# Adaptive layer norm, mLSTM mixing and top-two expert feed-forward block

A Trainium2 kernel in raw Bass, and a series of changes to it. Each change is traced through the code, then its result is given.

The kernel pipelines the batch rows over five engine queues. Each turn `body(b, ...)` runs the expert feed-forward of row b, ends the mixing part of row b + 1 and starts row b + 2, in steps `t` from `LAG` to `N + LAG - 1`. The PE fills eight PSUM banks, Scalar and Vector evacuate them, Pool takes normalisation arithmetic and part of the `hg_lo` work, and SP moves rows in and out. Expert products are split into high and low parts, with `hid`, `hg`, `hg_hi` and `hg_lo` kept in four rotating slots. Nothing is ordered automatically: counting semaphores, awaited at values such as `b * N + t`, carry every dependency between engines.

## The inputs

The reference program's inputs, by name, type and shape:

~~~text
L0_attn_x: float32 [8, 512, 128]
L0_attn_norm_w: float32 [128]
L0_attn_Wq: float32 [64, 128]
L0_attn_Wk: float32 [64, 128]
L0_attn_Wv: float32 [64, 128]
L0_attn_wi_w: float32 [1, 128]
L0_attn_wi_b: float32 [1]
L0_attn_wf_w: float32 [1, 128]
L0_attn_wf_b: float32 [1]
L0_attn_Wo: float32 [64, 128]
L0_attn_bo: float32 [64]
L0_attn_Wout: float32 [128, 64]
L0_ffn_Wr: float32 [128, 8]
L0_ffn_br: float32 [8]
L0_ffn_W1: float32 [8, 128, 256]
L0_ffn_b1: float32 [8, 256]
L0_ffn_W2: float32 [8, 256, 128]
L0_ffn_b2: float32 [8, 128]
L0_c: float32 [8, 128]
L0_wmod: float32 [128, 768]
~~~

## The kernel

This version passes the check below. Parts that the changes do not touch are left out, as marked.

~~~python
import concourse.bass as bass
from concourse import mybir
from contextlib import ExitStack
def adaln_mlstm_moe_kernel(
    nc: bass.Bass,
    x_in: bass.AP,
    norm_w: bass.AP,
    Wq: bass.AP,
    Wk: bass.AP,
    Wv: bass.AP,
    wi_w: bass.AP,
    wi_b: bass.AP,
    wf_w: bass.AP,
    wf_b: bass.AP,
    Wo: bass.AP,
    bo: bass.AP,
    Wout: bass.AP,
    Wr: bass.AP,
    br: bass.AP,
    W1: bass.AP,
    b1: bass.AP,
    W2: bass.AP,
# ... lines 23 to 26 left out
):
# ... lines 28 to 30 left out
    ALU = mybir.AluOpType
    ACT = mybir.ActivationFunctionType
    P = 128
    B, T, D = x_in.shape
    DH = Wq.shape[0]
    E = Wr.shape[1]
    FF = W1.shape[2]
    NT = T // P
    NU = FF // P
    N = E * NU
    LAG = 3
    NMOD = wmod.shape[1] // D
    LN_EPS, RMS_EPS = 1e-5, 1e-6
    SCALE = float(DH) ** -0.5
    FAR = 1e30
    NZ = DH + 2
    NVO = NZ + DH
    NS = DH + 1
    LO = 32
    GK = LO + E
    R_C, R_B1, R_WI, R_WF, R_NORM, R_END = 0, B, B + E * NU, B + E * NU + 1, B + E * NU + 2, B + E * NU + 3
    WIDTH = [T - P * j for j in range(NT)]
    START = [sum(WIDTH[:j]) for j in range(NT)]
    NW = sum(WIDTH)
    CONSTS = 8 + E
    POOL_STEPS = (1, 8, 9, 10, 11, 12, 13, 14, 15)
    LAST_STEPS = (1, 4, 6, 8, 10, 12)
    ctx = ExitStack()
    with ctx:
        def sb(name, shape, dt=fp32):
            return ctx.enter_context(nc.sbuf_tensor(name, shape, dt))
        def sem(name):
            return ctx.enter_context(nc.semaphore(name))
        ident = sb("ident", [P, P])
        ones = sb("ones", [P, P])
        tri = sb("tri", [P, P])
        far = sb("far", [P, P])
        mean_col = sb("mean_col", [P, 1])
        neg_row = sb("neg_row", [1, T])
# ... lines 70 to 75 left out
        wout_raw = sb("wout_raw", [D, DH])
        wmod_sb = sb("wmod_sb", [D, NMOD * D])
        w1_raw = sb("w1_raw", [D, E, FF])
        w2_raw = sb("w2_raw", [P, E, NU, D])
# ... lines 80 to 84 left out
        cols = sb("cols", [P, R_END])
        silu_c = sb("silu_c", [P, B])
        tanh_c = sb("tanh_c", [P, B])
        mods = sb("mods", [P, NMOD, B])
# ... lines 89 to 151 left out
        bank = [ctx.enter_context(nc.psum_tensor(f"bank{k}", [P, 512], fp32)) for k in range(8)]
# ... lines 153 to 170 left out
        s_tanhc = sem("s_tanhc")
        s_silu = sem("s_silu")
        s_mod = sem("s_mod")
        s_proj = sem("s_proj")
        s_dve0 = sem("s_dve0")
# ... lines 176 to 183 left out
        s_b2l = sem("s_b2l")
        s_whi = sem("s_whi")
        s_wlo = sem("s_wlo")
        s_st = [sem(f"s_st{k}") for k in range(2)]
        s_mv = [sem(f"s_mv{k}") for k in range(2)]
        s_ve = [sem(f"s_ve{k}") for k in range(2)]
        s_rs = [sem(f"s_rs{k}") for k in range(2)]
        s_xc = [sem(f"s_xc{k}") for k in range(2)]
        s_xn = [sem(f"s_xn{k}") for k in range(2)]
        s_xT = sem("s_xT")
        s_hT = sem("s_hT")
        s_sq = sem("s_sq")
        s_hga = sem("s_hga")
        s_qk = sem("s_qk")
        s_qkT = sem("s_qkT")
        s_kqlo = sem("s_kqlo")
        s_qz = sem("s_qz")
        s_ms = sem("s_ms")
        s_mse = sem("s_mse")
        s_rms = sem("s_rms")
        s_rms2 = sem("s_rms2")
        s_vz = sem("s_vz")
        s_z = sem("s_z")
        s_zp = sem("s_zp")
        s_v = sem("s_v")
# ... lines 209 to 249 left out
        s_hghi = sem("s_hghi")
        s_lo_dve = sem("s_lo_dve")
        s_lo_pool = sem("s_lo_pool")
        s_dn = sem("s_dn")
        s_ysb = sem("s_ysb")
# ... lines 255 to 257 left out
        def vzo(j, start, stop):
            o = j % 2 * NVO
            return (bA, bB)[j // 2][:, o + start:o + stop]
        block = ctx.enter_context(nc.Block())
        x_v = x_in.rearrange("b (j p) d -> b p j d", p=P)
        out_v = out.rearrange("b (j p) d -> b p j d", p=P)
        def row(ap, b):
            return ap[:, bass.ds(b * T, T)]
        def bcast(ap, n):
            return ap.unsqueeze(2).to_broadcast([ap.shape[0], ap.shape[1], n])
        def wait_apart(eng, of, value):
            value = eng.to_reg(value)
            eng.wait_ge(s_const, CONSTS)
            eng.wait_ge(of, value)
        def pool_steps(live):
            return POOL_STEPS if live(N) else LAST_STEPS
        def los(n, by_pool, steps=POOL_STEPS):
            return sum(1 for m in range(n + 1) if (m % N in steps) == by_pool)
        def last_turns(body):
            body(B - 3, True, True, False, lambda n: True)
            body(B - 2, True, False, False, lambda n: True)
            body(B - 1, False, False, False, lambda n: n < N)
        @block.sync
        def _(sp):
            def load_x(b, n, of):
                sp.dma_start(x_all[:, b * T:(b + n) * T].rearrange("p (j d) -> p j d", j=n * NT),
                             x_v[b:b + n].rearrange("b p j d -> p b j d").rearrange("p b j d -> p (b j) d")).then_inc(of, 16)
            sp.dma_start(small_rows[R_C:R_C + B, :], c_in).then_inc(s_small, 16)
            sp.dma_start(small_rows[R_B1:R_WI, :], b1.rearrange("e (u f) -> (e u) f", f=P)).then_inc(s_small, 16)
            sp.dma_start(small_rows[R_WI:R_WF, :], wi_w).then_inc(s_small, 16)
            load_x(0, 1, s_x0)
            sp.dma_start(wout_raw[:, :], Wout).then_inc(s_wqko, 16)
            sp.dma_start(wmod_sb[:, :], wmod).then_inc(s_wmod, 16)
            load_x(1, 1, s_x_row1)
            sp.dma_start(wr_sb[:, :], Wr).then_inc(s_bc, 16)
            sp.dma_start(zb_bc[:, 0:1], wi_b.partition_broadcast(P)).then_inc(s_bc, 16)
            sp.dma_start(zb_bc[:, 1:2], wf_b.partition_broadcast(P)).then_inc(s_bc, 16)
            sp.dma_start(bo_bc[:, :], bo.partition_broadcast(P)).then_inc(s_bc, 16)
            sp.dma_start(br_bc[:, :], br.partition_broadcast(P)).then_inc(s_bc, 16)
            sp.dma_start(w1_raw[:, :, :], W1.rearrange("e h f -> h e f")).then_inc(s_w1, 16)
            sp.dma_start(w2_raw[:, :, :, :].rearrange("f e u h -> f (e u) h"),
                         W2.rearrange("e (u f) h -> f (e u) h", f=P)).then_inc(s_w2, 16)
            sp.dma_start(b2_raw[0:E, :], b2).then_inc(s_b2, 16)
            sp.dma_start(b2_raw[LO:LO + E, :], b2).then_inc(s_b2, 16)
            load_x(2, B - 2, s_x_rest)
            with sp.Fori(0, B) as b:
                sp.wait_ge(s_o, b + 1)
                sp.dma_start(out_v[bass.ds(b, 1)].rearrange("b p j d -> p (b j) d"),
                             row(x_all, b).rearrange("p (j d) -> p j d", j=NT)).then_inc(s_out, 16)
            sp.wait_ge(s_out, 16 * B)
        @block.gpsimd
        def _(pool):
            g = nc.gpsimd
            pool.dma_start(vo_raw[0:DH, :], Wv).then_inc(s_wvo, 16)
            pool.dma_start(vo_raw[DH:2 * DH, :], Wo).then_inc(s_wvo, 16)
            g.memset(ident[:, :], 0.0).then_inc(s_pool, 1)
            g.memset(tri[:, :], 1.0).then_inc(s_pool, 1)
            g.memset(far[:, :], 0.0).then_inc(s_pool, 1)
            g.memset(minus_half[:, :], -0.5).then_inc(s_const, 1)
            g.memset(qz[0:DH, :].bitcast(fp32), 0.0).then_inc(s_const, 1)
            pool.wait_ge(s_pool, 3)
            g.affine_select(out=ident[:, :], in_=ident[:, :], compare_op=ALU.not_equal, fill=1.0, base=0,
                            pattern=[[-1, P]], channel_multiplier=1).then_inc(s_const, 1)
            g.memset(ones[:, :], 1.0).then_inc(s_const, 1)
            g.memset(mean_col[:, :], 1.0 / D).then_inc(s_const, 1)
            g.memset(neg_row[:, :], -3e38).then_inc(s_const, 1)
            for e in range(E):
                g.memset(iota_e[:, e:e + 1], float(e)).then_inc(s_const, 1)
            g.affine_select(out=tri[:, :], in_=tri[:, :], compare_op=ALU.is_ge, fill=0.0, base=0,
                            pattern=[[1, P]], channel_multiplier=-1).then_inc(s_const, 1)
            g.affine_select(out=far[:, :], in_=far[:, :], compare_op=ALU.is_ge, fill=FAR, base=0,
                            pattern=[[1, P]], channel_multiplier=-1).then_inc(s_const, 1)
            pool.wait_ge(s_const, CONSTS)
            def norm(k, b, first=False):
                wait_apart(pool, s_mv[k], b + 1)
                g.tensor_scalar(var_eps[k][:, :], mv[k][:, :, 1], LN_EPS, None, ALU.add).then_inc(s_ve[k], 1)
                if k == 0 and not first:
                    wait_apart(pool, s_xT, b)
                g.tensor_tensor(xn[k][:, :, :], row(x_all, b).rearrange("p (j d) -> p j d", j=NT),
                                bcast(mv[k][:, :, 0], D), ALU.subtract).then_inc(s_xc[k], 1)
                pool.wait_ge(s_ve[k], b + 1)
                g.tensor_tensor(rstd[k][:, :], var_eps[k][:, :], minus_half[:, :], ALU.pow).then_inc(s_rs[k], 1)
                pool.wait_ge(s_xc[k], b + 1)
                wait_apart(pool, s_rs[k], b + 1)
                g.tensor_tensor(xn[k][:, :, :], xn[k][:, :, :], bcast(rstd[k][:, :], D), ALU.mult).then_inc(s_xn[k], 1)
            def body(b, end, start, ahead, live):
                m1, m2 = b + 1, b + 2
                for t in range(LAG, N + LAG):
                    if t == 7 and end:
                        norm(1, m1)
                    if t == 8 and start:
                        pool.wait_ge(s_mse, m2 + 1)
                        g.tensor_tensor(rms[:, :], ms_eps[:, :], minus_half[:, :], ALU.pow).then_inc(s_rms, 1)
                    if t == 5 and ahead:
                        norm(0, b + 3)
                    if t == 10 and end:
                        pool.wait_ge(s_h2, m1 + 1)
                        pool.wait_ge(s_h2hi, m1 + 1)
                        g.tensor_tensor(row(h2_lo, m1), h2T[:, :], row(h2_hi, m1).bitcast(fp32), ALU.subtract).then_inc(s_h2lo, 1)
                    if live(t - 1) and (t - 1) % N in pool_steps(live):
                        k = (t - 1) % 4
                        pool.wait_ge(s_hghi, b * N + t)
                        g.tensor_tensor(hg_lo[k][:, :], hg[k][:, :], hg_hi[k][:, :].bitcast(fp32), ALU.subtract).then_inc(s_lo_pool, 1)
            norm(0, 0, first=True)
            g.memset(sel, 0.0).then_inc(s_sel0, 1)
            pool.wait_ge(s_sel0, 1)
            g.affine_select(out=sel, in_=sel, compare_op=ALU.not_equal, fill=1.0, base=0,
                            pattern=[[-1, E], [0, P]], channel_multiplier=1).then_inc(s_sel0, 1)
            pool.wait_ge(s_sel0, 2)
            g.affine_select(out=sel, in_=sel, compare_op=ALU.not_equal, fill=1.0, base=-LO,
                            pattern=[[-1, E], [0, P]], channel_multiplier=1).then_inc(s_sel0, 1)
            body(-2, False, True, True, lambda n: False)
            g.memset(gateT[:, :].bitcast(fp32), 0.0).then_inc(s_sel, 1)
            pool.wait_ge(s_whi, 1)
# ... lines 372 to 379 left out
        def _(act):
# ... lines 381 to 385 left out
            act.wait_ge(s_cols, 1)
            a.activation(tanh_c[:, :], cols[:, R_C:R_C + B], ACT.Tanh, scale=0.5).then_inc(s_tanhc, 1)
            act.wait_ge(s_mods, 1)
            act.wait_ge(s_dve0, 3)
            def weights(p, j):
                last = a.activation(ew[:, START[j]:START[j] + P], mb[:, j, :], ACT.Exp, bias=a_col[:, j:j + 1], scale=-1.0)
                if j < NT - 1:
                    last = a.activation(ew[:, START[j] + P:START[j] + WIDTH[j]], bB[:, P * (j + 1):T],
                                        ACT.Exp, bias=a_col[:, j:j + 1], scale=-1.0)
                last.then_inc(s_E, 1)
            def body(b, end, start, ahead, live, weights_hi=False):
                m1, m2 = b + 1, b + 2
                for t in range(LAG, N + LAG):
                    if live(t):
                        n = t % N
                        act.wait_ge(s_up, b * N + (t + 1))
                        a.activation(hid[n % 4][:, :], up_bank[n % 2][:, :], ACT.Relu,
                                     bias=cols[:, R_B1 + n:R_B1 + n + 1]).then_inc(s_hid, 1)
                    if t == 10 and end:
                        a.activation(row(h2_hi, m1), bC[:, :], ACT.Identity, bias=mods[:, 3, bass.ds(m1, 1)],
                                     scale=mods[:, 4, bass.ds(m1, 1)]).then_inc(s_h2hi, 1)
                    if t == N - 1 and end:
                        act.wait_ge(s_gT, m1 + 1)
                        a.activation(row(gateT, m1)[0:E, :], gate_bank[0][0:E, :], ACT.Copy).then_inc(s_ghi, 1)
                    if t == 7 and start:
                        act.wait_ge(s_qk, m2 + 1)
                        a.activation(kk[DH:2 * DH, :], bB[DH:2 * DH, :], ACT.Copy)
                        a.activation(qq[0:DH, :], bB[0:DH, :], ACT.Copy).then_inc(s_qkT, 1)
                    if live(t - 1):
                        k = (t - 1) % 4
                        act.wait_ge(s_hg, b * N + t)
                        a.activation(hg_hi[k][:, :], hg[k][:, :], ACT.Copy).then_inc(s_hghi, 1)
                    if weights_hi and t == 7:
                        act.wait_ge(s_w1, 16)
                        a.activation(w1_hi[:, :, :], w1_raw[:, :, :], ACT.Copy).then_inc(s_whi, 1)
                        act.wait_ge(s_w2, 16)
                        a.activation(w2_hi[:, :, :, :], w2_raw[:, :, :, :], ACT.Copy).then_inc(s_whi, 1)
                    if t == 4 and end:
                        act.wait_ge(s_hhT, m1 + 1)
                        a.activation(hhT[:, :], bB[0:DH, :], ACT.Copy).then_inc(s_hhc, 1)
                    if t == 5 and start:
                        act.wait_ge(s_xT, m2 + 1)
                        a.activation(hT[:, :], bA[:, :], ACT.Identity, bias=mods[:, 0, bass.ds(m2, 1)],
                                     scale=mods[:, 1, bass.ds(m2, 1)]).then_inc(s_hT, 1)
                    if t == 6 and start:
                        a.activation(sq[:, :], bA[:, :], ACT.Square, bias=mods[:, 0, bass.ds(m2, 1)],
                                     scale=mods[:, 1, bass.ds(m2, 1)]).then_inc(s_sq, 1)
                    if t == 8 and start:
                        a.activation(h_ga[:, :], hT[:, :], ACT.Copy, scale=mods[:, 2, bass.ds(m2, 1)]).then_inc(s_hga, 1)
                    if t == 9 and end:
                        act.wait_ge(s_x2T, m1 + 1)
                        a.activation(h2T[:, :], bC[:, :], ACT.Identity, bias=mods[:, 3, bass.ds(m1, 1)],
                                     scale=mods[:, 4, bass.ds(m1, 1)]).then_inc(s_h2, 1)
                    if t == 10 and start:
                        act.wait_ge(s_zo, m2 + 1)
                        a.activation(th[:, :, :], zo[:, :, :], ACT.Tanh, scale=0.5).then_inc(s_th, 1)
                    if t == 12 and end:
                        act.wait_ge(s_td, m1 + 1)
                        a.activation(top_e2[:, :], top_d[:, :], ACT.Exp).then_inc(s_te, 1)
                    if start and t in (14, 15, 16):
                        if t == 14:
                            act.wait_ge(s_mask, m2 + 1)
                        if t == 16:
                            weights(m2, 3)
                        weights(m2, t - 14)
                if live(N - 1):
                    act.wait_ge(s_dn, b * N + N)
                    a.activation(y_sb[:, :], y_bank[:, :], ACT.Copy, scale=mods[:, 5, bass.ds(b, 1)]).then_inc(s_ysb, 1)
            body(-2, False, True, True, lambda n: False, weights_hi=True)
            body(-1, True, True, True, lambda n: n >= N)
            with act.Fori(0, B - 3) as b:
# ... lines 457 to 459 left out
        def _(dve):
            v = nc.vector
            def norm_stats(k, b):
                for j in range(NT):
                    last = v.bn_stats(stats[k][:, j, :], x_all[:, bass.ds(b * T + j * P, P)])
                last.then_inc(s_st[k], 1)
            def norm_aggr(k, b):
                wait_apart(dve, s_st[k], b + 1)
                for j in range(NT):
                    last = v.bn_aggr(mv[k][:, j, :], stats[k][:, j, :])
                last.then_inc(s_mv[k], 1)
            dve.wait_ge(s_colsT, 1)
            v.tensor_copy(cols[:, :], bank[0][:, 0:R_END]).then_inc(s_cols, 1)
            dve.wait_ge(s_tanhc, 1)
            v.scalar_tensor_tensor(silu_c[:, :], tanh_c[:, :], 1.0, cols[:, R_C:R_C + B], ALU.add, ALU.mult).then_inc(s_silu, 1)
            dve.wait_ge(s_x0, 16)
            norm_stats(0, 0)
# ... lines 477 to 482 left out
            v.tensor_scalar(wvzo[:, NZ:NVO], bank[2][:, DH:2 * DH], nw, None, ALU.mult)
            v.tensor_copy(woutT[:, :], bank[3][0:DH, 0:D]).then_inc(s_proj, 1)
            dve.wait_ge(s_mod, 1)
            md = bank[4][:, 0:NMOD * B].rearrange("p (m b) -> p m b", m=NMOD)
            for m in (3, 0):
# ... lines 488 to 497 left out
            v.tensor_tensor(mag_g[:, 0, :], mag_g[:, 0, :], mods[:, 2, :], ALU.max)
            v.tensor_tensor(mag_g[:, 1, :], mag_g[:, 1, :], mods[:, 5, :], ALU.max).then_inc(s_dve0, 1)
            dve.wait_ge(s_dve0, 2)
            v.tensor_tensor(mods[:, 2, :], sign_g[:, 0, :], mag_g[:, 0, :], ALU.mult)
            v.tensor_tensor(mods[:, 5, :], sign_g[:, 1, :], mag_g[:, 1, :], ALU.mult).then_inc(s_dve0, 1)
            dve.wait_ge(s_const, CONSTS)
            def row_diag():
                dve.wait_ge(s_dve0, 3)
                v.tensor_tensor(diag_ga[:, :, :], ident[:, :].unsqueeze(1).to_broadcast([P, B, D]),
                                bcast(mods[:, 2, :], D), ALU.mult).then_inc(s_diag, 1)
            def row_weights():
                dve.wait_ge(s_gab, 2)
                for n in range(2):
                    v.scalar_tensor_tensor(wout_ga[:, 4 * n:4 * n + 4, :],
                                           bank[n][0:DH, :].rearrange("p (b d) -> p b d", b=4), 0.5,
                                           woutT[:, :].unsqueeze(1).to_broadcast([DH, 4, D]),
                                           ALU.mult, ALU.mult).then_inc(s_wga, 1)
            def b2_parts():
                dve.wait_ge(s_sel0, 3)
                v.tensor_copy(sel_r[:, :, :], sel).then_inc(s_sel, 1)
                v.memset(b2_hi[:, :].bitcast(fp32), 0.0)
                v.memset(b2_lo[:, :].bitcast(fp32), 0.0).then_inc(s_b2z, 1)
                dve.wait_ge(s_b2z, 1)
                dve.wait_ge(s_b2, 32)
                v.tensor_copy(b2_hi[0:E, :], b2_raw[0:E, :])
                v.tensor_copy(b2_hi[LO:LO + E, :], b2_raw[LO:LO + E, :]).then_inc(s_b2h, 1)
                dve.wait_ge(s_b2h, 1)
                v.tensor_tensor(b2_lo[0:E, :], b2_raw[0:E, :], b2_hi[0:E, :].bitcast(fp32), ALU.subtract).then_inc(s_b2l, 1)
            def scores_times_weights(m, j):
                src = (bC[:, 0:T], bA[:, 0:WIDTH[1]], bC[:, 0:WIDTH[2]], bA[:, WIDTH[1]:T])[j]
                dve.wait_ge(s_E, m * NT + (1, 2, 4, 3)[j])
                dve.wait_ge(s_S, m * NT + (1, 3, 4, 3)[j])
                w = ew[:, START[j]:START[j] + WIDTH[j]]
                v.tensor_tensor(w, w, src, ALU.mult).then_inc(s_P, 1)
            def body(b, end, start, ahead, live, first=False):
                m1, m2 = b + 1, b + 2
                def middle(t):
                    if end:
                        if t == 3:
                            dve.wait_ge(s_den, m1 * 2 + 2)
                            v.reciprocal(rden[:, :], den[:, :]).then_inc(s_rd, 1)
                        if t == 6:
                            wait_apart(dve, s_x1, m1 + 1)
                            norm_stats(1, m1)
                        if t == 11:
                            dve.wait_ge(s_lgp, m1 + 1)
                            v.tensor_tensor(lg[:, :, :], bC[:, 0:NT * E].rearrange("p (j e) -> p j e", j=NT),
                                            br_bc[:, :].unsqueeze(1).to_broadcast([P, NT, E]), ALU.add).then_inc(s_lg, 1)
                        if t == 12:
                            dve.wait_ge(s_mx, m1 + 1)
                            v.tensor_tensor(top_d[:, :], mx[:, :, 1], mx[:, :, 0], ALU.subtract).then_inc(s_td, 1)
                            for j in range(NT):
                                last = v.max_index(ix[:, j, :], mx[:, j, :], lg[:, j, :])
                            last.then_inc(s_ix, 1)
                        if t == 13:
                            dve.wait_ge(s_te, m1 + 1)
                            v.tensor_scalar(top_s[:, :], top_e2[:, :], 1.0, None, ALU.add).then_inc(s_ts, 1)
                            dve.wait_ge(s_ix, m1 + 1)
                            v.tensor_tensor(gate_a[:, :, :], iota_b, ix[:, :, 0:1].to_broadcast([P, NT, E]), ALU.is_equal)
                            v.tensor_tensor(gate_b[:, :, :], iota_b, ix[:, :, 1:2].to_broadcast([P, NT, E]), ALU.is_equal)
                    if start:
                        if t == 7:
                            dve.wait_ge(s_qkT, m2 + 1)
                            v.tensor_tensor(kk[0:DH, :], bB[DH:2 * DH, :], kk[DH:2 * DH, :].bitcast(fp32), ALU.subtract)
                            v.tensor_tensor(qq[DH:2 * DH, :], bB[0:DH, :], qq[0:DH, :].bitcast(fp32), ALU.subtract).then_inc(s_kqlo, 1)
                        if t == 8:
                            v.tensor_copy(qz[DH:2 * DH, :], qq[0:DH, :]).then_inc(s_qz, 1)
                        if t == 9:
                            dve.wait_ge(s_rms, m2 + 1)
                            v.tensor_tensor(rms2[:, :], rms[:, :], rms[:, :], ALU.mult).then_inc(s_rms2, 1)
                            v.reciprocal(rms_inv[:, :], rms[:, :])
                            v.tensor_copy(vs[:, :, DH], rms[:, :])
                    if ahead and t == 4:
                        norm_stats(0, b + 3)
                def after(t):
                    if end:
# ... lines 574 to 576 left out
                        if t == 5:
                            dve.wait_ge(s_x1p, m1 + 1)
                            v.tensor_tensor(row(x_all, m1), row(x_all, m1), bC[:, :], ALU.add).then_inc(s_x1, 1)
                        if t == 6:
                            norm_aggr(1, m1)
# ... lines 582 to 597 left out
                    if start:
# ... lines 599 to 601 left out
                        if t == 9:
# ... lines 603 to 612 left out
                            wait_apart(dve, s_z, m2 + 1)
                            v.tensor_tensor_scan(zp[:, :], ones[:, 0:NT - 1], zg[:, 0:NT - 1, 1], 0.0, ALU.mult, ALU.add).then_inc(s_zp, 1)
                            dve.wait_ge(s_rms2, m2 + 1)
                            for h in range(2):
# ... lines 617 to 634 left out
                    if ahead and t == 4:
                        if first:
                            dve.wait_ge(s_xn[0], 1)
                        norm_aggr(0, b + 3)
                for t in range(LAG, N + LAG):
                    if live(t):
                        n, k = t % N, t % 4
                        dve.wait_ge(s_gb, b * E + (t // NU + 1))
                        dve.wait_ge(s_hid, b * N + (t + 1))
                        v.tensor_tensor(hg[k][:, :], hid[k][:, :], gate_bank[n // NU % 2][:, :], ALU.mult).then_inc(s_hg, 1)
                    if t == N - 1 and end:
                        dve.wait_ge(s_ghi, m1 + 1)
                        v.tensor_tensor(row(gateT, m1)[LO:LO + E, :], gate_bank[0][0:E, :],
                                        row(gateT, m1)[0:E, :].bitcast(fp32), ALU.subtract).then_inc(s_glo, 1)
                    middle(t)
                    if live(t - 1) and (t - 1) % N not in pool_steps(live):
                        k = (t - 1) % 4
                        dve.wait_ge(s_hghi, b * N + t)
                        v.tensor_tensor(hg_lo[k][:, :], hg[k][:, :], hg_hi[k][:, :].bitcast(fp32), ALU.subtract).then_inc(s_lo_dve, 1)
                    after(t)
                    if first and t == 6:
                        row_diag()
                    if first and t == 17:
                        row_weights()
                    if first and t == 10:
                        b2_parts()
                if start:
                    dve.wait_ge(s_pv, m2 + 1)
# ... lines 663 to 666 left out
                    v.scalar_tensor_tensor(den[:, :], pv[:, :, DH], -1.0, den[:, :], ALU.mult, ALU.max).then_inc(s_den, 1)
                if live(N - 1):
                    dve.wait_ge(s_yT, b + 1)
                    v.tensor_tensor(row(x_all, b), row(x_all, b), bC[:, :], ALU.add).then_inc(s_o, 1)
            F0 = 8
            pv = bA[:, 0:NT * NS].rearrange("p (j n) -> p j n", j=NT)
            vz = [k[:, 0:2 * NVO].rearrange("p (j n) -> p j n", j=2) for k in (bA, bB)]
            iota_b = iota_e[:, :].unsqueeze(1).to_broadcast([P, NT, E])
            dve.wait_ge(s_bc, 80)
            dve.wait_ge(s_x_row1, 16)
            body(-2, False, True, True, lambda n: False, first=True)
            dve.wait_ge(s_x_rest, 16)
            body(-1, True, True, True, lambda n: n >= N)
            with dve.Fori(0, B - 3) as b:
                body(b, True, True, True, lambda n: True)
            last_turns(body)
        @block.tensor
        def _(pe):
            t_ = nc.tensor
            pe.wait_ge(s_const, 3)
            pe.wait_ge(s_small, 80)
            t_.transpose(bank[0][:, 0:R_END], small_rows[:, :], ident[0:R_END, 0:R_END]).then_inc(s_colsT, 1)
            pe.wait_ge(s_wqko, 48)
            pe.wait_ge(s_wvo, 32)
            t_.transpose(bank[1][:, 0:2 * DH], qk_raw[:, :], ident[:, :])
            t_.transpose(bank[2][:, 0:2 * DH], vo_raw[:, :], ident[:, :])
            t_.transpose(bank[3][0:DH, 0:D], wout_raw[:, :], ident[:, :]).then_inc(s_wT, 1)
            pe.wait_ge(s_silu, 1)
            pe.wait_ge(s_wmod, 16)
            for m in range(NMOD):
                last = t_.matmul(bank[4][:, m * B:(m + 1) * B], wmod_sb[:, m * D:(m + 1) * D], silu_c[:, :], start=True, stop=True)
            last.then_inc(s_mod, 1)
            pe.wait_ge(s_proj, 1)
            pe.wait_ge(s_const, CONSTS)
            def row_weights(n):
                pe.wait_ge(s_diag, 1)
                t_.matmul(bank[n][:, :], ones[:, :], diag_ga[:, 4 * n:4 * n + 4, :].rearrange("p b d -> p (b d)"),
                          start=True, stop=True).then_inc(s_gab, 1)
            def scores(j, dst):
                t_.matmul(dst, kk[:, j * P:(j + 1) * P], qq[:, j * P:T], start=True, stop=False)
                t_.matmul(dst, kk[:, j * P:(j + 1) * P], qz[:, j * P:T], start=False, stop=True).then_inc(s_S, 1)
            def chain(b, end, start, t):
                m1, m2 = b + 1, b + 2
                if end:
                    if t == 4:
                        pe.wait_ge(s_hga, m1 + 1)
                        pe.wait_ge(s_rd, m1 + 1)
                        for j in range(NT):
                            t_.matmul(bC[:, j * P:(j + 1) * P], h_ga[:, j * P:(j + 1) * P], ident[:, :], start=j == 0, stop=False,
                                      is_transpose=True, skip_group_check=True)
                        wait_apart(pe, s_hh, m1 + 1)
                        for j in range(NT):
                            last = t_.transpose(bB[0:DH, j * P:(j + 1) * P], hh[:, j, :], ident[:, :])
                        last.then_inc(s_hhT, 1)
                    if t == 5:
                        wait_apart(pe, s_hhc, m1 + 1)
                        wg = wout_ga[:, :, :].rearrange("p b d -> p (b d)")[:, bass.ds(m1 * D, D)]
                        for j in range(NT):
                            last = t_.matmul(bC[:, j * P:(j + 1) * P], hhT[:, j * P:(j + 1) * P], wg, start=False, stop=j == NT - 1,
                                             skip_group_check=True)
                        last.then_inc(s_x1p, 1)
                if start:
                    if t == 4:
# ... lines 730 to 732 left out
                        for j in range(NT):
                            last = t_.transpose(bA[:, j * P:(j + 1) * P], xn[0][:, j, :], ident[:, :])
                        last.then_inc(s_xT, 1)
                    if t == 6:
                        pe.wait_ge(s_hT, m2 + 1)
                        t_.matmul(bB[:, :], wqk[:, :], hT[:, :], start=True, stop=True).then_inc(s_qk, 1)
                    if t == 7:
                        pe.wait_ge(s_sq, m2 + 1)
# ... lines 741 to 749 left out
                if start:
                    if t == 11:
# ... lines 752 to 754 left out
                        F = bA[:, F0:F0 + NT]
                        t_.matmul(F, tri[:, :], zg[:, :, 1], start=True, stop=False, skip_group_check=True)
                        pe.wait_ge(s_zp, m2 + 1)
                        t_.matmul(F[:, 1:NT], ones[:, :], zp[:, :], start=False, stop=True, skip_group_check=True).then_inc(s_F, 1)
                    if t == 12:
                        pe.wait_ge(s_a, m2 + 1)
                        for j in range(NT):
                            last = t_.transpose(bA[0:1, j * P:(j + 1) * P], a_col[:, j:j + 1], ident[:, :])
                        last.then_inc(s_aT, 1)
                        if end:
                            pe.wait_ge(s_lg, m1 + 1)
                        pe.wait_ge(s_qz, m2 + 1)
                        scores(0, bC[:, 0:T])
                    if t == 13:
                        pe.wait_ge(s_zo, m2 + 1)
                        pe.wait_ge(s_M, m2 + 1)
                        t_.matmul(bB[:, :], ones[0:1, :], m_row[0:1, :], start=True, stop=True).then_inc(s_Mb, 1)
                    if t == 14:
                        scores(1, bA[:, 0:WIDTH[1]])
                        scores(3, bA[:, WIDTH[1]:T])
                    if t == 16:
                        wait_apart(pe, s_P, m2 * NT + 1)
                        scores(2, bC[:, 0:WIDTH[2]])
                    if t == 18:
                        pe.wait_ge(s_P, m2 * NT + NT)
                        for q in range(NT):
                            for j in range(q + 1):
                                o = START[j] + (q - j) * P
                                last = t_.matmul(bA[:, q * NS:(q + 1) * NS], ew[:, o:o + P], vs[:, j, :], start=j == 0, stop=j == q)
                        last.then_inc(s_pv, 1)
            def keep_busy(n):
                for _ in range(n):
                    t_.matmul(bank[3][:, 0:P], ident[:, :], ones[:, :], start=True, stop=True)
            def body(b, end, start, ahead, live, first=False, opening=False):
                for t in range(LAG, N + LAG):
                    if first or opening and t < N - 1:
                        keep_busy(2)
                    if opening and t == 5:
                        pe.wait_ge(s_wga, 2)
                    if live(t):
                        n = t % N
                        e, u = divmod(n, NU)
                        own = b if t < N else b + 1
                        if opening and t == N:
                            pe.wait_ge(s_wlo, 2)
                            pe.wait_ge(s_h2lo, 1)
                        if t == N and not opening:
                            wait_apart(pe, s_h2lo, own + 1)
                        if not (opening and t < N + 2):
                            pe.wait_ge(s_hid, b * N + (t - 1))
                        w_hi, w_lo = (w[:, e, u * P:(u + 1) * P] for w in (w1_hi, w1_lo))
                        hx, hl, dst = row(h2_hi, own), row(h2_lo, own), up_bank[n % 2][:, :]
                        t_.matmul(dst, w_hi, hx, start=True, stop=False)
                        t_.matmul(dst, w_lo, hx, start=False, stop=False)
                        t_.matmul(dst, w_hi, hl, start=False, stop=True).then_inc(s_up, 1)
                    if t == (N - 2 if opening else N - 1) and end:
                        pe.wait_ge(s_gates, b + 2)
                        if live(N - 1):
                            wait_apart(pe, s_hg, b * N + (N - 2))
                        for k in range(NT):
                            last = t_.transpose(gate_bank[0][0:E, k * P:(k + 1) * P], gates[:, k, :], ident[:, :])
                        last.then_inc(s_gT, 1)
                    if live(t - LAG):
                        n, k = (t - LAG) % N, (t - LAG) % 4
                        e, u = divmod(n, NU)
                        w_hi, w_lo = w2_hi[:, e, u, :], w2_lo[:, e, u, :]
                        pe.wait_ge(s_hghi, b * N + (n + 1))
                        t_.matmul(y_bank[:, :], w_hi, hg_hi[k][:, :], start=n == 0, stop=False)
                        t_.matmul(y_bank[:, :], w_lo, hg_hi[k][:, :], start=False, stop=False)
                        if n == 0:
                            t_.matmul(y_bank[:, :], b2_hi[:, :], row(gateT, b), start=False, stop=False)
                            t_.matmul(y_bank[:, :], b2_lo[:, :], row(gateT, b), start=False, stop=False)
                        if n in pool_steps(live):
                            pe.wait_ge(s_lo_pool, b * los(N - 1, True) + los(n, True, pool_steps(live)))
                        else:
                            pe.wait_ge(s_lo_dve, b * los(N - 1, False) + los(n, False, pool_steps(live)))
                        t_.matmul(y_bank[:, :], w_hi, hg_lo[k][:, :], start=False, stop=n == N - 1).then_inc(s_dn, 1)
                    if live(t) and t % NU == 0:
                        own, e = (b, t // NU) if t < N else (b + 1, t // NU - E)
                        if t == N:
                            wait_apart(pe, s_glo, own + 1)
                        elif not (opening and t < N + 3):
                            wait_apart(pe, s_hg, b * N + (t - 2))
                        t_.matmul(gate_bank[e % 2][:, :], sel_r[:, e, :], row(gateT, own), start=True, stop=True).then_inc(s_gb, 1)
                    if t == 9 and start:
                        wait_apart(pe, s_kqlo, b + 3)
                        pe.wait_ge(s_mse, b + 3)
                        for j in range(NT):
                            last = t_.matmul(vzo(j, 0, NVO), hT[:, j * P:(j + 1) * P], wvzo[:, :], start=True, stop=True)
                        last.then_inc(s_vz, 1)
                    if t == 11 and end:
                        pe.wait_ge(s_h2hi, b + 2)
                        for j in range(NT):
                            last = t_.matmul(bC[:, j * E:(j + 1) * E], h2T[:, j * P:(j + 1) * P], wr_sb[:, :], start=True, stop=True)
                        last.then_inc(s_lgp, 1)
                    chain(b, end, start, t)
                    if first and t in (8, 10):
                        row_weights((t - 8) // 2)
                if live(N - 1):
                    pe.wait_ge(s_ysb, b + 1)
                    for k in range(NT):
                        last = t_.transpose(bC[:, k * P:(k + 1) * P], y_sb[:, k * P:(k + 1) * P], ident[:, :])
                    last.then_inc(s_yT, 1)
            F0 = 8
            body(-2, False, True, True, lambda n: False, first=True)
            pe.wait_ge(s_bc, 80)
            pe.wait_ge(s_sel, 2)
# ... lines 862 to 866 left out
_INS = ["L0_attn_x", "L0_attn_norm_w", "L0_attn_Wq", "L0_attn_Wk", "L0_attn_Wv", "L0_attn_wi_w", "L0_attn_wi_b",
        "L0_attn_wf_w", "L0_attn_wf_b", "L0_attn_Wo", "L0_attn_bo", "L0_attn_Wout", "L0_ffn_Wr", "L0_ffn_br",
        "L0_ffn_W1", "L0_ffn_b1", "L0_ffn_W2", "L0_ffn_b2", "L0_c", "L0_wmod"]
def kernel(**inputs):
# ... lines 871 to 876 left out
    for name in _INS:
        a = _np.ascontiguousarray(inputs[name])
        arrays[f"in_{name}_dram"] = a
        args.append(nc.dram_tensor(f"in_{name}_dram", a.shape, _mybir.dt.from_np(a.dtype), kind="ExternalInput").ap())
    shape = inputs["L0_attn_x"].shape
    args.append(nc.dram_tensor("out_0_dram", shape, _mybir.dt.float32, kind="ExternalOutput").ap())
# ... lines 883 to 886 left out
~~~

## The check

Each version is built for the chip and then run in the instruction-level simulator with its race detector on. The run must end, and the outputs must be finite and agree with the reference within bounds. A version can fail by a data race (a PSUM bank conflict among them), a semaphore race, a deadlock, NaN or inf, wrong values, a read of memory that it has not written, or a refusal by the build. The simulator fills memory that was never written with NaN and refuses most reads of bytes that still belong to an earlier tile.

## Change 1, to the kernel above

~~~diff
--- before.py
+++ after.py
@@ -54,7 +54,6 @@
     NW = sum(WIDTH)
     CONSTS = 8 + E
     POOL_STEPS = (1, 8, 9, 10, 11, 12, 13, 14, 15)
-    LAST_STEPS = (1, 4, 6, 8, 10, 12)
     ctx = ExitStack()
     with ctx:
         def sb(name, shape, dt=fp32):
@@ -269,10 +268,8 @@
             value = eng.to_reg(value)
             eng.wait_ge(s_const, CONSTS)
             eng.wait_ge(of, value)
-        def pool_steps(live):
-            return POOL_STEPS if live(N) else LAST_STEPS
-        def los(n, by_pool, steps=POOL_STEPS):
-            return sum(1 for m in range(n + 1) if (m % N in steps) == by_pool)
+        def los(n, by_pool):
+            return sum(1 for m in range(n + 1) if (m % N in POOL_STEPS) == by_pool)
         def last_turns(body):
             body(B - 3, True, True, False, lambda n: True)
             body(B - 2, True, False, False, lambda n: True)
@@ -354,7 +351,7 @@
                         pool.wait_ge(s_h2, m1 + 1)
                         pool.wait_ge(s_h2hi, m1 + 1)
                         g.tensor_tensor(row(h2_lo, m1), h2T[:, :], row(h2_hi, m1).bitcast(fp32), ALU.subtract).then_inc(s_h2lo, 1)
-                    if live(t - 1) and (t - 1) % N in pool_steps(live):
+                    if live(t - 1) and (t - 1) % N in POOL_STEPS:
                         k = (t - 1) % 4
                         pool.wait_ge(s_hghi, b * N + t)
                         g.tensor_tensor(hg_lo[k][:, :], hg[k][:, :], hg_hi[k][:, :].bitcast(fp32), ALU.subtract).then_inc(s_lo_pool, 1)
@@ -647,7 +644,7 @@
                         v.tensor_tensor(row(gateT, m1)[LO:LO + E, :], gate_bank[0][0:E, :],
                                         row(gateT, m1)[0:E, :].bitcast(fp32), ALU.subtract).then_inc(s_glo, 1)
                     middle(t)
-                    if live(t - 1) and (t - 1) % N not in pool_steps(live):
+                    if live(t - 1) and (t - 1) % N not in POOL_STEPS:
                         k = (t - 1) % 4
                         dve.wait_ge(s_hghi, b * N + t)
                         v.tensor_tensor(hg_lo[k][:, :], hg[k][:, :], hg_hi[k][:, :].bitcast(fp32), ALU.subtract).then_inc(s_lo_dve, 1)
@@ -712,8 +709,7 @@
                         pe.wait_ge(s_hga, m1 + 1)
                         pe.wait_ge(s_rd, m1 + 1)
                         for j in range(NT):
-                            t_.matmul(bC[:, j * P:(j + 1) * P], h_ga[:, j * P:(j + 1) * P], ident[:, :], start=j == 0, stop=False,
-                                      is_transpose=True, skip_group_check=True)
+                            t_.transpose(bC[:, j * P:(j + 1) * P], h_ga[:, j * P:(j + 1) * P], ident[:, :])
                         wait_apart(pe, s_hh, m1 + 1)
                         for j in range(NT):
                             last = t_.transpose(bB[0:DH, j * P:(j + 1) * P], hh[:, j, :], ident[:, :])
@@ -824,10 +820,10 @@
                         if n == 0:
                             t_.matmul(y_bank[:, :], b2_hi[:, :], row(gateT, b), start=False, stop=False)
                             t_.matmul(y_bank[:, :], b2_lo[:, :], row(gateT, b), start=False, stop=False)
-                        if n in pool_steps(live):
-                            pe.wait_ge(s_lo_pool, b * los(N - 1, True) + los(n, True, pool_steps(live)))
+                        if n in POOL_STEPS:
+                            pe.wait_ge(s_lo_pool, b * los(N - 1, True) + los(n, True))
                         else:
-                            pe.wait_ge(s_lo_dve, b * los(N - 1, False) + los(n, False, pool_steps(live)))
+                            pe.wait_ge(s_lo_dve, b * los(N - 1, False) + los(n, False))
                         t_.matmul(y_bank[:, :], w_hi, hg_lo[k][:, :], start=False, stop=n == N - 1).then_inc(s_dn, 1)
                     if live(t) and t % NU == 0:
                         own, e = (b, t // NU) if t < N else (b + 1, t // NU - E)
~~~

The change removes `LAST_STEPS` and `pool_steps`, so `POOL_STEPS` divides the `hg_lo` work in every turn, and it writes the `h_ga` blocks into `bC` with `t_.transpose`. Two things are to be checked: whether the three engines agree on the `s_lo_pool` and `s_lo_dve` counts in the last turn, and whether the later `start=False` matmuls with `wg` add to all `NT` blocks of `bC`.

In the last turn `live` is `lambda n: n < N`. Pool writes `hg_lo` where `(t - 1) % N in POOL_STEPS`, Vector where it is not, and the PE branches on `n in POOL_STEPS`. Pool posts nine times per row. Step 1 of a row is posted one turn early, so the last turn opens with `s_lo_pool` at 9b + 1. Step 8 makes it 9b + 2, which equals the PE's `b * los(N - 1, True) + los(8, True)`. The three engines agree.

`scores(0, bC[:, 0:T])` is one matmul output, so the four 128-column blocks of `bC` share one 2 KiB bank. The old call cleared once, by `start=j == 0`. Each `t_.transpose` is a group of its own with its own start. The Trainium skill, on its PSUM page, states that a starting matmul clears the written bits of the whole bank in the quadrants it writes, and leaves the data.

All four quadrants are written, so after j = 3 only block 3 has its bits set. The `wg` matmuls with `start=False` add there and overwrite blocks 0, 1 and 2. `x_all` receives those three blocks without their `h_ga` term.

Verdict: it gives wrong values.

Result: the version gave wrong values.

~~~text
output 0 (8, 512, 128): relative error 2.024e-01 (under 2e-2 is asked for); farthest at (7, 263, 23): 4.1102294921875 for 2.9116249084472656
~~~

## Change 2, to the kernel above

~~~diff
--- before.py
+++ after.py
@@ -683,6 +683,9 @@
         @block.tensor
         def _(pe):
             t_ = nc.tensor
+            def keep_busy(n):
+                for _ in range(n):
+                    t_.matmul(bank[3][:, 0:P], ident[:, :], ones[:, :], start=True, stop=True)
             pe.wait_ge(s_const, 3)
             pe.wait_ge(s_small, 80)
             t_.transpose(bank[0][:, 0:R_END], small_rows[:, :], ident[0:R_END, 0:R_END]).then_inc(s_colsT, 1)
@@ -709,11 +712,11 @@
                 m1, m2 = b + 1, b + 2
                 if end:
                     if t == 4:
-                        pe.wait_ge(s_hga, m1 + 1)
                         pe.wait_ge(s_rd, m1 + 1)
+                        dg = diag_ga[:, :, :].rearrange("p b d -> p (b d)")[:, bass.ds(m1 * D, D)]
                         for j in range(NT):
-                            t_.matmul(bC[:, j * P:(j + 1) * P], h_ga[:, j * P:(j + 1) * P], ident[:, :], start=j == 0, stop=False,
-                                      is_transpose=True, skip_group_check=True)
+                            t_.matmul(bC[:, j * P:(j + 1) * P], hT[:, j * P:(j + 1) * P], dg, start=j == 0, stop=False,
+                                      skip_group_check=True)
                         wait_apart(pe, s_hh, m1 + 1)
                         for j in range(NT):
                             last = t_.transpose(bB[0:DH, j * P:(j + 1) * P], hh[:, j, :], ident[:, :])
@@ -782,12 +785,9 @@
                                 o = START[j] + (q - j) * P
                                 last = t_.matmul(bA[:, q * NS:(q + 1) * NS], ew[:, o:o + P], vs[:, j, :], start=j == 0, stop=j == q)
                         last.then_inc(s_pv, 1)
-            def keep_busy(n):
-                for _ in range(n):
-                    t_.matmul(bank[3][:, 0:P], ident[:, :], ones[:, :], start=True, stop=True)
             def body(b, end, start, ahead, live, first=False, opening=False):
                 for t in range(LAG, N + LAG):
-                    if first or opening and t < N - 1:
+                    if first and t > 4 or opening and t < N - 1:
                         keep_busy(2)
                     if opening and t == 5:
                         pe.wait_ge(s_wga, 2)
~~~

The change fills `bC` with matmuls of `hT` by a slice of `diag_ga` instead of transposing `h_ga`, drops the `s_hga` wait, and starts `keep_busy` later in the first turn. Two things are to be checked: whether `hT` still holds row `m1` when the new matmuls read it, and whether every access that the `s_hga` wait ordered is ordered by another wait.

Scalar writes `hT` for row b + 2 at `t == 5` of turn b, after `act.wait_ge(s_xT, m2 + 1)`. The new matmuls, at `t == 4` of turn b, need row m1 = b + 1, written one turn earlier and awaited then by `pe.wait_ge(s_hT, m2 + 1)`. In turn b, `s_xT` reaches b + 3 through the `xn[0]` transposes, which the PE issues after the new matmuls. The Trainium skill, on its TensorE page, states that matmuls complete in program order, so row m1 stands until it has been read.

The `s_hga` wait put the read of `h_ga` behind Scalar's write. The new operands are `hT` and `diag_ga`. Vector writes `diag_ga` at step 6 of the first turn, and the PE awaits `s_diag` in `row_weights` at steps 8 and 10, before any `end` turn.

Vector's reads of `bC` in the previous turn precede the reciprocal in its FIFO queue, and `s_rd` is still awaited. Scalar's `h2T` and `h2_hi` reads are covered by `s_h2hi`, awaited at step 11. A diagonal `dg` yields the same scaled block, and `start=j == 0` still clears once.

Verdict: it passes the check.

Result: the version passed the check.

## Change 3, to the kernel above

~~~diff
--- before.py
+++ after.py
@@ -354,7 +354,7 @@
                         pool.wait_ge(s_h2, m1 + 1)
                         pool.wait_ge(s_h2hi, m1 + 1)
                         g.tensor_tensor(row(h2_lo, m1), h2T[:, :], row(h2_hi, m1).bitcast(fp32), ALU.subtract).then_inc(s_h2lo, 1)
-                    if live(t - 1) and (t - 1) % N in pool_steps(live):
+                    if live(t - 1) and (t - 1) % N in POOL_STEPS:
                         k = (t - 1) % 4
                         pool.wait_ge(s_hghi, b * N + t)
                         g.tensor_tensor(hg_lo[k][:, :], hg[k][:, :], hg_hi[k][:, :].bitcast(fp32), ALU.subtract).then_inc(s_lo_pool, 1)
@@ -683,6 +683,9 @@
         @block.tensor
         def _(pe):
             t_ = nc.tensor
+            def keep_busy(n):
+                for _ in range(n):
+                    t_.matmul(bank[3][:, 0:P], ident[:, :], ones[:, :], start=True, stop=True)
             pe.wait_ge(s_const, 3)
             pe.wait_ge(s_small, 80)
             t_.transpose(bank[0][:, 0:R_END], small_rows[:, :], ident[0:R_END, 0:R_END]).then_inc(s_colsT, 1)
@@ -782,12 +785,9 @@
                                 o = START[j] + (q - j) * P
                                 last = t_.matmul(bA[:, q * NS:(q + 1) * NS], ew[:, o:o + P], vs[:, j, :], start=j == 0, stop=j == q)
                         last.then_inc(s_pv, 1)
-            def keep_busy(n):
-                for _ in range(n):
-                    t_.matmul(bank[3][:, 0:P], ident[:, :], ones[:, :], start=True, stop=True)
             def body(b, end, start, ahead, live, first=False, opening=False):
                 for t in range(LAG, N + LAG):
-                    if first or opening and t < N - 1:
+                    if first and t > 4 or opening and t < N - 1:
                         keep_busy(2)
                     if opening and t == 5:
                         pe.wait_ge(s_wga, 2)
~~~

The change makes the Pool engine test `POOL_STEPS` instead of `pool_steps(live)`, moves the definition of `keep_busy`, and skips its calls at steps 3 and 4 of the first turn. Two things are to be checked: whether the remaining `keep_busy` calls write `bank[3]` only after its copy into `woutT`, and whether each last-turn `hg_lo` step has exactly one writer, counted on the semaphore that the PE awaits.

`keep_busy` is called only inside `body`, and the first `body` call comes after `pe.wait_ge(s_proj, 1)`. The `woutT` copy posts `s_proj`, so `bank[3]` is free by then, and skipping steps 3 and 4 only removes writes.

In the last turn, b = B - 1, `live(N)` is false, so Vector and the PE use `LAST_STEPS` = (1, 4, 6, 8, 10, 12) while Pool uses `POOL_STEPS`. Vector leaves steps 4 and 6 to Pool, and Pool's first step of this turn is 8. Steps 9, 11, 13, 14 and 15 have two writers, a second fault that lies beyond the stall.

Before this turn Pool has posted nine per row plus step 1 of this row: 9b + 1. At `t == 7` the PE handles n = 4 and waits for 9b + 2. Pool's next post is step 8, behind `s_hghi` at `b * N + 9`, which Scalar posts at its step 9. Scalar stops at its step 8 on `s_up` at `b * N + 9`. The PE posts that at its step 8, behind the wait for 9b + 2. The circle is closed.

Verdict: it deadlocks.

Result: the version deadlocked.

~~~text
DeadlockException: Deadlock detected!
simulate(): machine quiescent with 39 timeline(s) still parked — deadlock:
  core 0 I-1753: parked on SemWait { wait: SyncWait { sync_type: semaphore, id: 197, ant_name: Some("s_gb"), wait_mode: sem_ge_imm, wait_value: Some(61), wait_reg: None }, receive_overhead_ns: 11 }
  core 0 I-3024: parked on DeviceAcquire { device: Engine { engine: PE, component: WAIT_STAGE }, role: OTHER, parts: DeviceParts { mask: 65535, mode: 0 } }
  core 0 I-3024: parked on SemWait { wait: SyncWait { sync_type: semaphore, id: 203, ant_name: Some("s_lo_pool"), wait_mode: sem_ge_imm, wait_value: Some(65), wait_reg: None }, receive_overhead_ns: 29 }
  core 0 I-3026: parked on DeviceAcquire { device: Engine { engine: PE, component: WAIT_STAGE }, role: OTHER, parts: DeviceParts { mask: 65535, mode: 0 } }
[cut]
~~~

## Change 4, to the kernel above

~~~diff
--- before.py
+++ after.py
@@ -354,7 +354,7 @@
                         pool.wait_ge(s_h2, m1 + 1)
                         pool.wait_ge(s_h2hi, m1 + 1)
                         g.tensor_tensor(row(h2_lo, m1), h2T[:, :], row(h2_hi, m1).bitcast(fp32), ALU.subtract).then_inc(s_h2lo, 1)
-                    if live(t - 1) and (t - 1) % N in pool_steps(live):
+                    if live(t - 1) and (t - 1) % N in POOL_STEPS:
                         k = (t - 1) % 4
                         pool.wait_ge(s_hghi, b * N + t)
                         g.tensor_tensor(hg_lo[k][:, :], hg[k][:, :], hg_hi[k][:, :].bitcast(fp32), ALU.subtract).then_inc(s_lo_pool, 1)
~~~

The change makes the Pool engine choose its `hg_lo` steps by `POOL_STEPS` in every turn, where it used `pool_steps(live)`. Two things are to be checked: whether Pool and Vector together write `hg_lo` exactly once for each step of the last turn, and whether each PE wait on `s_lo_pool` or `s_lo_dve` there is reached only after the `hg_lo` slot it guards is written.

In the last turn, b = B - 1, `live` is `n < N`, so `pool_steps(live)` gives `LAST_STEPS` = (1, 4, 6, 8, 10, 12). Vector skips those steps and the PE expects Pool on them. Pool itself now goes by `POOL_STEPS`, whose entries are 1 and 8 to 15, and step 1 was already done in the turn before. Steps 4 and 6 have no writer. Steps 9, 11, 13, 14 and 15 have two, a race that is never reached.

The PE's waits for n = 0 to 3 are met: Vector writes steps 0, 2 and 3, and `s_lo_pool` stands at 9b + 1 through step 1. For n = 4, at `t == 7`, the PE waits for 9b + `los(4, True, LAST_STEPS)` = 9b + 2.

Pool's next increment belongs to step 8 and first needs `s_hghi` at `b * N + 9`. Scalar posts that at its step 9, but at step 8 it waits for `s_up` at `b * N + 9`. The matmul posting that belongs to the PE's step 8, queued after the unmet wait. PE, Pool and Scalar wait on one another.

Verdict: it deadlocks.

Result: the version deadlocked.

~~~text
DeadlockException: Deadlock detected!
simulate(): machine quiescent with 39 timeline(s) still parked — deadlock:
  core 0 I-1753: parked on SemWait { wait: SyncWait { sync_type: semaphore, id: 197, ant_name: Some("s_gb"), wait_mode: sem_ge_imm, wait_value: Some(61), wait_reg: None }, receive_overhead_ns: 11 }
  core 0 I-3028: parked on DeviceAcquire { device: Engine { engine: PE, component: WAIT_STAGE }, role: OTHER, parts: DeviceParts { mask: 65535, mode: 0 } }
  core 0 I-3028: parked on SemWait { wait: SyncWait { sync_type: semaphore, id: 203, ant_name: Some("s_lo_pool"), wait_mode: sem_ge_imm, wait_value: Some(65), wait_reg: None }, receive_overhead_ns: 29 }
  core 0 I-3030: parked on DeviceAcquire { device: Engine { engine: PE, component: WAIT_STAGE }, role: OTHER, parts: DeviceParts { mask: 65535, mode: 0 } }
[cut]
~~~

## Change 5, on top of change 2

~~~diff
--- before.py
+++ after.py
@@ -54,7 +54,6 @@
     NW = sum(WIDTH)
     CONSTS = 8 + E
     POOL_STEPS = (1, 8, 9, 10, 11, 12, 13, 14, 15)
-    LAST_STEPS = (1, 4, 6, 8, 10, 12)
     ctx = ExitStack()
     with ctx:
         def sb(name, shape, dt=fp32):
@@ -193,7 +192,6 @@
         s_xT = sem("s_xT")
         s_hT = sem("s_hT")
         s_sq = sem("s_sq")
-        s_hga = sem("s_hga")
         s_qk = sem("s_qk")
         s_qkT = sem("s_qkT")
         s_kqlo = sem("s_kqlo")
@@ -269,10 +267,8 @@
             value = eng.to_reg(value)
             eng.wait_ge(s_const, CONSTS)
             eng.wait_ge(of, value)
-        def pool_steps(live):
-            return POOL_STEPS if live(N) else LAST_STEPS
-        def los(n, by_pool, steps=POOL_STEPS):
-            return sum(1 for m in range(n + 1) if (m % N in steps) == by_pool)
+        def los(n, by_pool):
+            return sum(1 for m in range(n + 1) if (m % N in POOL_STEPS) == by_pool)
         def last_turns(body):
             body(B - 3, True, True, False, lambda n: True)
             body(B - 2, True, False, False, lambda n: True)
@@ -354,7 +350,7 @@
                         pool.wait_ge(s_h2, m1 + 1)
                         pool.wait_ge(s_h2hi, m1 + 1)
                         g.tensor_tensor(row(h2_lo, m1), h2T[:, :], row(h2_hi, m1).bitcast(fp32), ALU.subtract).then_inc(s_h2lo, 1)
-                    if live(t - 1) and (t - 1) % N in pool_steps(live):
+                    if live(t - 1) and (t - 1) % N in POOL_STEPS:
                         k = (t - 1) % 4
                         pool.wait_ge(s_hghi, b * N + t)
                         g.tensor_tensor(hg_lo[k][:, :], hg[k][:, :], hg_hi[k][:, :].bitcast(fp32), ALU.subtract).then_inc(s_lo_pool, 1)
@@ -430,8 +426,6 @@
                     if t == 6 and start:
                         a.activation(sq[:, :], bA[:, :], ACT.Square, bias=mods[:, 0, bass.ds(m2, 1)],
                                      scale=mods[:, 1, bass.ds(m2, 1)]).then_inc(s_sq, 1)
-                    if t == 8 and start:
-                        a.activation(h_ga[:, :], hT[:, :], ACT.Copy, scale=mods[:, 2, bass.ds(m2, 1)]).then_inc(s_hga, 1)
                     if t == 9 and end:
                         act.wait_ge(s_x2T, m1 + 1)
                         a.activation(h2T[:, :], bC[:, :], ACT.Identity, bias=mods[:, 3, bass.ds(m1, 1)],
@@ -647,7 +641,7 @@
                         v.tensor_tensor(row(gateT, m1)[LO:LO + E, :], gate_bank[0][0:E, :],
                                         row(gateT, m1)[0:E, :].bitcast(fp32), ALU.subtract).then_inc(s_glo, 1)
                     middle(t)
-                    if live(t - 1) and (t - 1) % N not in pool_steps(live):
+                    if live(t - 1) and (t - 1) % N not in POOL_STEPS:
                         k = (t - 1) % 4
                         dve.wait_ge(s_hghi, b * N + t)
                         v.tensor_tensor(hg_lo[k][:, :], hg[k][:, :], hg_hi[k][:, :].bitcast(fp32), ALU.subtract).then_inc(s_lo_dve, 1)
@@ -683,9 +677,6 @@
         @block.tensor
         def _(pe):
             t_ = nc.tensor
-            def keep_busy(n):
-                for _ in range(n):
-                    t_.matmul(bank[3][:, 0:P], ident[:, :], ones[:, :], start=True, stop=True)
             pe.wait_ge(s_const, 3)
             pe.wait_ge(s_small, 80)
             t_.transpose(bank[0][:, 0:R_END], small_rows[:, :], ident[0:R_END, 0:R_END]).then_inc(s_colsT, 1)
@@ -785,9 +776,12 @@
                                 o = START[j] + (q - j) * P
                                 last = t_.matmul(bA[:, q * NS:(q + 1) * NS], ew[:, o:o + P], vs[:, j, :], start=j == 0, stop=j == q)
                         last.then_inc(s_pv, 1)
+            def keep_busy(n):
+                for _ in range(n):
+                    t_.matmul(bank[3][:, 0:P], ident[:, :], ones[:, :], start=True, stop=True)
             def body(b, end, start, ahead, live, first=False, opening=False):
                 for t in range(LAG, N + LAG):
-                    if first and t > 4 or opening and t < N - 1:
+                    if first or opening and t < N - 1:
                         keep_busy(2)
                     if opening and t == 5:
                         pe.wait_ge(s_wga, 2)
@@ -824,10 +818,10 @@
                         if n == 0:
                             t_.matmul(y_bank[:, :], b2_hi[:, :], row(gateT, b), start=False, stop=False)
                             t_.matmul(y_bank[:, :], b2_lo[:, :], row(gateT, b), start=False, stop=False)
-                        if n in pool_steps(live):
-                            pe.wait_ge(s_lo_pool, b * los(N - 1, True) + los(n, True, pool_steps(live)))
+                        if n in POOL_STEPS:
+                            pe.wait_ge(s_lo_pool, b * los(N - 1, True) + los(n, True))
                         else:
-                            pe.wait_ge(s_lo_dve, b * los(N - 1, False) + los(n, False, pool_steps(live)))
+                            pe.wait_ge(s_lo_dve, b * los(N - 1, False) + los(n, False))
                         t_.matmul(y_bank[:, :], w_hi, hg_lo[k][:, :], start=False, stop=n == N - 1).then_inc(s_dn, 1)
                     if live(t) and t % NU == 0:
                         own, e = (b, t // NU) if t < N else (b + 1, t // NU - E)
~~~

The change deletes the `h_ga` activation and `s_hga`, uses `POOL_STEPS` for the `hg_lo` split in every turn, and restores the earlier place and condition of `keep_busy`. Two things are to be checked: whether no remaining instruction reads `h_ga` or relies on `s_hga`, and whether Pool, Vector and PE agree on the `hg_lo` writers and the `s_lo_pool` and `s_lo_dve` counts in the last turn.

In the version it starts from, the PE forms the residual term at `t == 4` from `hT` and `dg` after `pe.wait_ge(s_rd, m1 + 1)`. The deleted activation read `hT` and filled `h_ga`, which that term does not use and no other printed line reads; no printed line awaits `s_hga` any more. Row m1 of `hT` was awaited through `s_hT` one turn earlier. Scalar overwrites it at `t == 5` only after `s_xT` reaches m2 + 1, posted by transposes that the PE issues behind the new matmuls. `diag_ga` was awaited through `s_diag` in the first turn.

Pool now writes `hg_lo` on `POOL_STEPS`, Vector on the other steps, and the PE branches on the same tuple, so each step has one writer. Before the last turn Pool has posted 9b + 1. Steps 8 to 15 raise `s_lo_pool` to 9b + 9, and the PE waits for 9b + 2 at n = 8 up to 9b + 9 at n = 15. Vector has posted step 0 early and adds the rest in order, matching `los(n, False)`.

`keep_busy` at steps 3 and 4 of the first turn still follows the `s_proj` and `s_const` waits.

Verdict: it passes the check.

Result: the version passed the check.
